# A change to a kernel

A Trainium2 kernel in Tile. Each change is traced through the code before it is run; then its result is given, and at the end why.

## The kernel

This version passes the check below.

~~~python
from contextlib import ExitStack
import concourse.bass as bass
import concourse.tile as tile
from concourse import mybir
from concourse.masks import make_identity
from concourse._compat import with_exitstack
F32 = mybir.dt.float32
I32 = mybir.dt.int32
AF = mybir.ActivationFunctionType
ALU = mybir.AluOpType
AX = mybir.AxisListType
PSUM = bass.MemoryType.PSUM
P = 128
EPS = 1e-5
NEG = -9000000000000000.0
BS = 16
HB = BS // 2
NK = P // BS
GB = 4
GC = 2
NH, DH = 8, 32
NT = 8
def bcast(ap, pos, n):
    dims = [list(d) for d in ap.ap]
    return bass.AP(tensor=ap.tensor, offset=ap.offset, ap=dims[:pos] + [[0, n]] + dims[pos:])
@with_exitstack
def kernel_body(ctx: ExitStack, tc: tile.TileContext, x, adj, w, out):
    nc = tc.nc
    NB = x.shape[0]
    x_t = x.rearrange("b n c -> n b c")
    adj_t = adj.rearrange("b n m -> n b m")
    out_t = out.rearrange("b n c -> n b c")
    const = ctx.enter_context(tc.tile_pool(name="const", bufs=1))
    def cst(name, shape, dtype=F32):
        return const.tile(shape, dtype, tag=name, name=name)
    ident = cst("ident", [P, P])
    make_identity(nc, ident)
    nhalf = cst("nhalf", [P, GB])
    nc.vector.memset(nhalf, -0.5)
    ones_row = cst("ones_row", [1, P])
    nc.vector.memset(ones_row, 1.0)
    def column(name, ap, twice=False):
        t = cst(name, [P, 1])
        n = ap.shape[0]
        src = ap.rearrange("(c o) -> c o", o=1)
        nc.sync.dma_start(t[0:n], src)
        if twice:
            nc.sync.dma_start(t[n : 2 * n], src)
        return t
    b1 = column("b1", w["L0_gnn_b1"], True)
    g1 = column("g1", w["L0_gnn_g1"], True)
    be1 = column("be1", w["L0_gnn_be1"], True)
    bg = column("bg", w["L0_gnn_bg"])
    gg = column("gg", w["L0_gnn_gg"])
    beg = column("beg", w["L0_gnn_beg"])
    qb = column("qb", w["L3_gnn_qb"])
    kb = column("kb", w["L3_gnn_kb"])
    w_slide = cst("w_slide", [P, 55])
    nc.vector.memset(w_slide, 0.0)
    w2_col = w["L0_gnn_W2"].rearrange("u o -> o u")
    nc.sync.dma_start(w_slide[0:64, 23:24], w2_col)
    nc.sync.dma_start(w_slide[64:128, 31:32], w2_col)
    w1T = cst("w1T", [P, 64])
    wgT = cst("wgT", [P, P])
    wtT = cst("wtT", [P, 2, P])
    qwT = cst("qwT", [P, P])
    kwT = cst("kwT", [P, P])
    vwT = cst("vwT", [P, P])
    pwT = cst("pwT", [P, P])
    w1c = cst("w1c", [P, NH, DH])
    f1w = cst("f1w", [P, NH])
    f2bc = cst("f2bc", [P, NH, P])
    w2c = cst("w2c", [P, 2, P])
    g1bc = cst("g1bc", [P, 2, P])
    g2bc = cst("g2bc", [P, 2, P])
    a1bc = cst("a1bc", [P, P])
    a2bc = cst("a2bc", [P, P])
    aT = cst("aT", [P, NT, P])
    bt_row = cst("bt_row", [1, P])
    vb_row = cst("vb_row", [1, P])
    pb_row = cst("pb_row", [1, P])
    b2_row = cst("b2_row", [1, P])
    half_upper = cst("half_upper", [P, P])
    q_avg = cst("q_avg", [P, P])
    with tc.tile_pool(name="wload", bufs=2) as wl, tc.tile_pool(
        name="wps", bufs=2, space=PSUM
    ) as wps:
        def transposed(dst, src):
            n = src.shape[0]
            raw = wl.tile([P, P], F32, tag="raw", name="raw")
            nc.sync.dma_start(raw[0:n, :], src)
            pt = wps.tile([P, P], F32, tag="pt", name="pt")
            nc.tensor.transpose(pt[:, 0:n], raw[0:n, :], ident[0:n, 0:n])
            nc.scalar.copy(dst, pt[:, 0:n])
        transposed(w1T, w["L0_gnn_W1"])
        transposed(wgT, w["L0_gnn_Wg"])
        for s in range(2):
            transposed(wtT[:, s, :], w["L0_gnn_Wt"][:, s * P : (s + 1) * P])
        transposed(qwT, w["L3_gnn_qw"])
        transposed(kwT, w["L3_gnn_kw"])
        transposed(vwT, w["L3_gnn_vw"])
        transposed(pwT, w["L3_gnn_pw"])
        nc.sync.dma_start(w1c, w["L1_gnn_W1"].rearrange("h f d -> f h d"))
        a1b = wl.tile([P, NH, 2 * DH], F32, tag="a1b", name="a1b")
        nc.sync.dma_start(a1b, bcast(w["L1_gnn_a1"], 0, P))
        prod = wl.tile([P, NH, DH], F32, tag="prod", name="prod")
        nc.vector.tensor_tensor(prod, w1c, a1b[:, :, 0:DH], ALU.mult)
        nc.vector.tensor_reduce(f1w, prod, AX.X, ALU.add)
        prod = wl.tile([P, NH, DH], F32, tag="prod", name="prod")
        nc.vector.tensor_tensor(prod, w1c, a1b[:, :, DH : 2 * DH], ALU.mult)
        f2w = wl.tile([P, NH], F32, tag="f2w", name="f2w")
        nc.vector.tensor_reduce(f2w, prod, AX.X, ALU.add)
        nc.vector.tensor_copy(f2bc, bcast(f2w, 2, P))
        nc.sync.dma_start(w2c, w["L1_gnn_W2"].rearrange("(s k) c -> k s c", k=P))
        a2b = wl.tile([P, 2, P], F32, tag="a2b", name="a2b")
        nc.sync.dma_start(a2b, bcast(w["L1_gnn_a2"].rearrange("(s c) -> s c", s=2), 0, P))
        for s, dst in ((0, g1bc), (1, g2bc)):
            prod2 = wl.tile([P, 2, P], F32, tag="prod2", name="prod2")
            nc.vector.tensor_tensor(prod2, w2c, bcast(a2b[:, s, :], 1, 2), ALU.mult)
            gw = wl.tile([P, 2], F32, tag="gw", name="gw")
            nc.vector.tensor_reduce(gw, prod2, AX.X, ALU.add)
            nc.vector.tensor_copy(dst, bcast(gw, 2, P))
        for src, dst in ((w["L2_gnn_a1"], a1bc), (w["L2_gnn_a2"], a2bc)):
            acol = wl.tile([P, 1], F32, tag="acol", name="acol")
            nc.sync.dma_start(acol, src)
            nc.vector.tensor_copy(dst, acol.to_broadcast([P, P]))
        araw = wl.tile([P, P, NT], F32, tag="araw", name="araw", bufs=1)
        nc.sync.dma_start(araw, w["L3_gnn_a"])
        nc.vector.tensor_copy(aT, araw.rearrange("d e t -> d t e"))
        for src, dst in (
            (w["L0_gnn_bt"], bt_row),
            (w["L3_gnn_vb"], vb_row),
            (w["L3_gnn_pb"], pb_row),
        ):
            nc.sync.dma_start(dst, src.rearrange("(o c) -> o c", o=1))
        b2s = wl.tile([1, 1], F32, tag="b2s", name="b2s")
        nc.sync.dma_start(b2s, w["L0_gnn_b2"].rearrange("(o c) -> o c", o=1))
        nc.vector.tensor_copy(b2_row, b2s.to_broadcast([1, P]))
        nc.gpsimd.memset(half_upper, 1.0)
        nc.gpsimd.affine_select(
            out=half_upper, in_=half_upper, compare_op=ALU.is_ge, fill=0.0, base=0,
            pattern=[[1, P]], channel_multiplier=-1,
        )
        hid = wl.tile([P, P], F32, tag="raw", name="hid")
        nc.vector.tensor_scalar(hid, ident, 0.5, None, ALU.mult)
        nc.vector.tensor_tensor(half_upper, half_upper, hid, ALU.subtract)
        for s in range(2):
            nc.vector.tensor_tensor(
                q_avg[:, s * 64 : s * 64 + 64], hid[:, 0:64], hid[:, 64:128], ALU.add
            )
    y_pool = ctx.enter_context(tc.tile_pool(name="y_pool", bufs=1))
    yT = y_pool.tile([P, NB, P], F32, tag="yT", name="yT")
    y_mv = y_pool.tile([P, NB // GB, 2], F32, tag="y_mv", name="y_mv")
    y_sc = cst("y_sc", [P, 1])
    y_bi = cst("y_bi", [P, 1])
    def normalised(pool, xt, G, rs_tag):
        s6 = pool.tile([P, G, 6], F32, tag="ln_s6", name="ln_s6")
        mv = pool.tile([P, G, 2], F32, tag="ln_mv", name="ln_mv")
        for g in range(G):
            nc.vector.bn_stats(s6[:, g, :], xt[:, g, :])
            nc.vector.bn_aggr(mv[:, g, :], s6[:, g, :])
        ve = pool.tile([P, G], F32, tag="ln_ve", name="ln_ve")
        nc.vector.tensor_scalar(ve, mv[:, :, 1], EPS, None, ALU.add)
        rs = pool.tile([P, G], F32, tag="ln_rs", name="ln_rs")
        nc.gpsimd.tensor_tensor(rs, ve, nhalf[:, 0:G], ALU.pow)
        xn = pool.tile([P, G, P], F32, tag="ln_xn", name="ln_xn")
        for g in range(G):
            nc.vector.tensor_scalar(
                xn[:, g, :], xt[:, g, :], mv[:, g, 0:1], rs[:, g : g + 1], ALU.subtract, ALU.mult
            )
        return xn
    def mean_var(pool, groups, pairs, pooled=None):
        def total(values, tag):
            acc = pool.tile([P, 1], F32, tag=tag, name=tag)
            for i, (wt, v) in enumerate(values):
                s = pool.tile([P, 1], F32, tag="mv_s", name="mv_s")
                nc.vector.tensor_reduce(s, v, AX.X, ALU.add)
                if i == 0:
                    nc.vector.tensor_scalar(acc, s, wt, None, ALU.mult)
                else:
                    nc.vector.scalar_tensor_tensor(acc, s, wt, acc, ALU.mult, ALU.add)
            if pooled is None:
                return acc
            pq = pooled.tile([P, 1], F32, tag="pt", name="mv_ps")
            nc.tensor.matmul(pq, q_avg, acc, start=True, stop=True)
            res = pool.tile([P, 1], F32, tag=tag + "q", name=tag + "q")
            nc.vector.tensor_copy(res, pq)
            return res
        mean = total([(wt, m) for wt, m, _ in groups], "mv_m")
        spread = []
        for wt, m, v in groups:
            dev = pool.tile([P, pairs], F32, tag="mv_dev", name="mv_dev")
            nc.vector.tensor_scalar(dev, m, mean, None, ALU.subtract)
            nc.vector.tensor_tensor(dev, dev, dev, ALU.mult)
            nc.vector.tensor_tensor(dev, dev, v, ALU.add)
            spread.append((wt, dev))
        return mean, total(spread, "mv_v")
    def affine(pool, sc, bi, mean, var, bias, gain, shift):
        ve = pool.tile([P, 1], F32, tag="af_ve", name="af_ve")
        nc.vector.tensor_scalar(ve, var, EPS, None, ALU.add)
        rs = pool.tile([P, 1], F32, tag="af_rs", name="af_rs")
        nc.gpsimd.tensor_tensor(rs, ve, nhalf[:, 0:1], ALU.pow)
        nc.vector.tensor_tensor(sc, rs, gain, ALU.mult)
        if bias is None:
            off = pool.tile([P, 1], F32, tag="af_off", name="af_off")
            nc.vector.tensor_scalar(off, mean, -1.0, None, ALU.mult)
        else:
            mb = pool.tile([P, 1], F32, tag="af_mb", name="af_mb")
            nc.vector.tensor_tensor(mb, mean, bias, ALU.add)
            off = pool.tile([P, 1], F32, tag="af_off", name="af_off")
            nc.vector.tensor_tensor(off, bias, mb, ALU.subtract)
        nc.vector.scalar_tensor_tensor(bi, off, sc, shift, ALU.mult, ALU.add)
    with tc.tile_pool(name="h_pool", bufs=1) as h_pool:
        hT = h_pool.tile([P, NB, P], F32, tag="hT", name="hT")
        h_sc = h_pool.tile([P, 1], F32, tag="h_sc", name="h_sc")
        h_bi = h_pool.tile([P, 1], F32, tag="h_bi", name="h_bi")
        def pair_block(dpool, ppool, b, k):
            i0, n = BS * k, P - BS * k
            d = dpool.tile([P, BS * P], F32, tag="d", name="d")
            dv = d[:, 0 : BS * n].rearrange("p (i j) -> p i j", i=BS)
            hb = hT[:, b, :]
            nc.vector.tensor_tensor(
                dv, bcast(hb[:, i0:P], 1, BS), bcast(hb[:, i0 : i0 + BS], 2, n), ALU.subtract
            )
            nc.scalar.activation(dv, dv, AF.Abs)
            ni = HB // 2 if n * HB > 512 else HB
            ph = ppool.tile([P, 2, 512], F32, tag="ph", name="ph")
            for s in range(HB // ni):
                for a in range(2):
                    r0 = HB * a + ni * s
                    nc.tensor.matmul(
                        ph[64 * a : 64 * a + 64, s, 0 : ni * n], w1T, dv[:, r0 : r0 + ni, :],
                        start=True, stop=True,
                    )
            return ph, n, ni
        blocks = [(b, k) for b in range(NB) for k in range(NK)]
        with tc.tile_pool(name="a2", bufs=2) as a2, tc.tile_pool(
            name="a_d", bufs=3
        ) as a_d, tc.tile_pool(name="a_ph", bufs=3, space=PSUM) as a_ph, tc.tile_pool(
            name="a_ps", bufs=2, space=PSUM
        ) as a_ps:
            st = a2.tile([P, 4, NB], F32, tag="st", name="st", bufs=1)
            def load_norm(g):
                b0 = g * GB
                xg = a2.tile([P, GB, P], F32, tag="xg", name="xg")
                nc.sync.dma_start(xg, x_t[:, b0 : b0 + GB, :])
                xn = normalised(a2, xg, GB, "rs")
                pt = a_ps.tile([P, GB, P], F32, tag="pt", name="pt")
                for i in range(GB):
                    nc.tensor.transpose(pt[:, i, :], xn[:, i, :], ident)
                nc.scalar.activation(hT[:, b0 : b0 + GB, :], pt, AF.Relu)
            stats = {}
            n_once = NK
            n_twice = sum(2 if (P - BS * k) * HB > 512 else 1 for k in range(NK - 1))
            def block_stats(b, k, ph, n, ni):
                if k == 0:
                    stats["once"] = a2.tile([P, n_once, 6], F32, tag="once", name="once")
                    stats["twice"] = a2.tile([P, n_twice, 6], F32, tag="twice", name="twice")
                    stats["n"] = 0
                once, twice = stats["once"], stats["twice"]
                ns = HB // ni
                v = ph[:, 0:ns, 0 : ni * n].rearrange("p s (i j) -> p s i j", j=n)
                for s in range(ns):
                    if n > BS:
                        nc.vector.bn_stats(twice[:, stats["n"], :], v[:, s, :, BS:n])
                        stats["n"] += 1
                nc.vector.bn_stats(
                    once[:, k, :], v[:, :, :, 0:BS] if ns > 1 else v[:, 0, :, 0:BS]
                )
                if k == NK - 1:
                    mv = a2.tile([P, 4], F32, tag="mv", name="mv")
                    nc.vector.bn_aggr(mv[:, 0:2], once.rearrange("p a b -> p (a b)"))
                    nc.vector.bn_aggr(mv[:, 2:4], twice.rearrange("p a b -> p (a b)"))
                    nc.vector.tensor_copy(st[:, :, b], mv)
            load_norm(0)
            ahead = pair_block(a_d, a_ph, *blocks[0])
            for i, (b, k) in enumerate(blocks):
                if k == NK // 2 and b % GB == GB // 2 and b // GB + 1 < NB // GB:
                    load_norm(b // GB + 1)
                now = ahead
                if i + 1 < len(blocks):
                    ahead = pair_block(a_d, a_ph, *blocks[i + 1])
                block_stats(b, k, *now)
            share = BS / P
            mean, var = mean_var(
                a2,
                [
                    (share / NB, st[:, 0, :], st[:, 1, :]),
                    ((1.0 - share) / NB, st[:, 2, :], st[:, 3, :]),
                ],
                NB,
                a_ps,
            )
            affine(a2, h_sc, h_bi, mean, var, b1, g1, be1)
        with tc.tile_pool(name="b2", bufs=2) as b2p, tc.tile_pool(
            name="b_d", bufs=2
        ) as b_d, tc.tile_pool(name="b_ph", bufs=2, space=PSUM) as b_ph, tc.tile_pool(
            name="b_s", bufs=2, space=PSUM
        ) as b_s, tc.tile_pool(name="b_ps", bufs=2, space=PSUM) as b_ps:
            uppers = []
            for i in range(2):
                u = b2p.tile([P, GB, P], F32, tag=f"u{i}", name=f"u{i}", bufs=1)
                nc.gpsimd.memset(u, 0.0)
                uppers.append(u)
            scores = {}
            adjs = {}
            def block_scores(b, k, ph, n, ni):
                ns = HB // ni
                zs = b2p.tile([P, HB * P], F32, tag="zs", name="zs")
                zv = zs[:, 0 : HB * n]
                nc.scalar.activation(
                    zv.rearrange("p (s e) -> p s e", s=ns), ph[:, 0:ns, 0 : ni * n],
                    AF.Identity, bias=h_bi, scale=h_sc,
                )
                nc.vector.scalar_tensor_tensor(zv, zv, 0.01, zv, ALU.mult, ALU.max)
                if k == 0:
                    scores[b] = b_s.tile([P, P], F32, tag="sc", name="sc")
                sc = scores[b]
                q = BS * k // 32 * 32
                for r in range(HB):
                    t = BS * k - q + r
                    nc.tensor.matmul(
                        sc[q : q + 32, BS * k : P], w_slide[:, 23 - t : 55 - t],
                        zv[:, r * n : (r + 1) * n],
                        start=BS * k == q and r == 0,
                        stop=BS * (k + 1) == q + 32 and r == HB - 1,
                    )
                if k == NK - 1:
                    u = uppers[b // GB % 2]
                    for q in range(0, P, 32):
                        nc.vector.tensor_tensor(
                            u[q : q + 32, b % GB, q:P], sc[q : q + 32, q:P],
                            half_upper[q : q + 32, q:P], ALU.mult,
                        )
                    del scores[b]
            def attention(g):
                b0 = g * GB
                u = uppers[g % 2]
                flat = "p g j -> p (g j)"
                pz = b_ps.tile([P, GB, P], F32, tag="pb", name="pz")
                for i in range(GB):
                    nc.tensor.matmul(pz[:, i, :], hT[:, b0 + i, :], wgT, start=True, stop=True)
                zg = b2p.tile([P, GB, P], F32, tag="zg", name="zg")
                nc.scalar.copy(zg, pz)
                yield
                negm = b2p.tile([P, GB, P], F32, tag="negm", name="negm")
                nc.vector.tensor_scalar(negm, adjs.pop(g), 0, NEG, ALU.is_le, ALU.mult)
                yield
                pl = b_ps.tile([P, GB, P], F32, tag="pb", name="pl")
                plf = pl.rearrange(flat)
                nc.tensor.matmul(plf, ident, u.rearrange(flat), start=True, stop=False)
                for i in range(GB):
                    nc.tensor.matmul(pl[:, i, :], u[:, i, :], ident, start=False, stop=False)
                nc.tensor.matmul(pl, ones_row, bcast(b2_row, 1, GB), start=False, stop=False)
                nc.tensor.matmul(plf, ident, negm.rearrange(flat), start=False, stop=True)
                yield
                mx = b2p.tile([P, GB], F32, tag="mx", name="mx")
                nc.vector.tensor_reduce(mx, pl, AX.X, ALU.max)
                e = b2p.tile([P, GB, P], F32, tag="e", name="e")
                nc.vector.tensor_tensor(e, pl, bcast(mx, 2, P), ALU.subtract)
                yield
                nc.scalar.activation(e, e, AF.Exp)
                yield
                sm = b2p.tile([P, GB], F32, tag="sm", name="sm")
                nc.vector.tensor_reduce(sm, e, AX.X, ALU.add)
                ri = b2p.tile([P, GB], F32, tag="ri", name="ri")
                nc.vector.reciprocal(ri, sm)
                nc.vector.tensor_tensor(e, e, bcast(ri, 2, P), ALU.mult)
                yield
                pt = b_ps.tile([P, GB, P], F32, tag="pb", name="pt")
                for i in range(GB):
                    nc.tensor.transpose(pt[:, i, :], e[:, i, :], ident)
                yield
                eT = b2p.tile([P, GB, P], F32, tag="eT", name="eT")
                nc.scalar.copy(eT, pt)
                yield
                py = b_ps.tile([P, GB, P], F32, tag="pb", name="py")
                for i in range(GB):
                    nc.tensor.matmul(py[:, i, :], zg[:, i, :], eT[:, i, :], start=True, stop=True)
                yield
                nc.scalar.activation(yT[:, b0 : b0 + GB, :], py, AF.Identity, bias=bg)
                yield
                y6 = b2p.tile([P, GB, 6], F32, tag="y6", name="y6")
                for i in range(GB):
                    nc.vector.bn_stats(y6[:, i, :], yT[:, b0 + i, :])
                nc.vector.bn_aggr(y_mv[:, g, :], y6.rearrange("p a b -> p (a b)"))
            tail = iter(())
            ahead = pair_block(b_d, b_ph, *blocks[0])
            for i, (b, k) in enumerate(blocks):
                if k == 0 and b % GB == 0:
                    adjs[b // GB] = b2p.tile([P, GB, P], I32, tag="adj", name="adj")
                    nc.sync.dma_start(adjs[b // GB], adj_t[:, b : b + GB, :])
                now = ahead
                if i + 1 < len(blocks):
                    ahead = pair_block(b_d, b_ph, *blocks[i + 1])
                block_scores(b, k, *now)
                next(tail, None)
                if k == NK - 1 and b % GB == GB - 1:
                    tail = attention(b // GB)
            for _ in tail:
                pass
            n_parts = NB // GB
            mean, var = mean_var(
                b2p, [(1.0 / n_parts, y_mv[:, :, 0], y_mv[:, :, 1])], n_parts
            )
            affine(b2p, y_sc, y_bi, mean, var, None, gg, beg)
        with tc.tile_pool(name="c2", bufs=2) as c2, tc.tile_pool(name="c3", bufs=3) as c3, tc.tile_pool(
            name="c6", bufs=6
        ) as c6, tc.tile_pool(name="c_ps", bufs=8, space=PSUM) as c_ps:
            flat = "p g j -> p (g j)"
            def psum(name, m=GC):
                return c_ps.tile([P, m, P], F32, tag="ps", name=name)
            def short(m, name, dtype=F32):
                return c2.tile(
                    [P, m, P], dtype, tag=f"tr{m}", name=name, bufs=10 if m == GC else 6
                )
            def transposed_relu(xn):
                pt = psum("pt")
                for g in range(GC):
                    nc.tensor.transpose(pt[:, g, :], xn[:, g, :], ident)
                t = c2.tile([P, GC, P], F32, tag="hT", name="hTc", bufs=3)
                nc.scalar.activation(t, pt, AF.Relu)
                return t
            def exponentials(l, m, src=None):
                src = l if src is None else src
                mx = c3.tile([P, m], F32, tag=f"mx{m}", name="mx")
                nc.vector.tensor_reduce(mx, src, AX.X, ALU.max)
                nc.vector.tensor_tensor(l, src, bcast(mx, 2, P), ALU.subtract)
                nc.scalar.activation(l, l, AF.Exp)
            def leaky(z, m, slope):
                zc = short(m, "zc")
                nc.scalar.copy(zc, z)
                l = short(m, "l")
                nc.vector.scalar_tensor_tensor(
                    l.rearrange(flat), z.rearrange(flat), slope, zc.rearrange(flat),
                    ALU.mult, ALU.max,
                )
                return l
            def transposes(e, m):
                pt = psum("pt", m)
                for g in range(m):
                    nc.tensor.transpose(pt[:, g, :], e[:, g, :], ident)
                eT = short(m, "eT")
                nc.scalar.copy(eT, pt)
                return eT
            def reciprocal_sums(e):
                sm = c3.tile([P, GC], F32, tag="sm", name="sm")
                nc.vector.tensor_reduce(sm, e, AX.X, ALU.add)
                ri = c3.tile([P, GC], F32, tag="ri", name="ri")
                nc.vector.reciprocal(ri, sm)
                return ri
            def elu(xh, ex):
                nc.scalar.activation(ex, xh, AF.Exp)
                nc.vector.tensor_scalar(ex, ex, 1.0, -1.0, ALU.min, ALU.add)
                nc.vector.scalar_tensor_tensor(ex, xh, 0.0, ex, ALU.max, ALU.add)
            def state(name):
                return c6.tile([P, GC, P], F32, tag="xs", name=name)
            loaded = {}
            def load(g):
                b0 = g * GC
                xg = c2.tile([P, GC, P], F32, tag="xg", name="xg")
                nc.sync.dma_start(xg, x_t[:, b0 : b0 + GC, :])
                ad = c2.tile([P, GC, P], I32, tag="adj", name="adj", bufs=3)
                nc.sync.dma_start(ad, adj_t[:, b0 : b0 + GC, :])
                loaded[g] = xg, ad
            def single_head(z, values, after):
                l = leaky(z, GC, 0.2)
                yield
                exponentials(l, GC)
                yield
                ri = reciprocal_sums(l)
                eT = transposes(l, GC)
                yield
                po = psum("po")
                for g in range(GC):
                    nc.tensor.matmul(po[:, g, :], eT[:, g, :], values[:, g, :], start=True, stop=True)
                yield
                xh = short(GC, "xh1")
                nc.vector.tensor_tensor(xh, po, bcast(ri, 2, P), ALU.mult)
                ex = short(GC, "ex1")
                elu(xh.rearrange(flat), ex.rearrange(flat))
                xo = state("xo")
                nc.vector.tensor_tensor(xo, ex, after, ALU.add)
                return xo
            def group(g):
                b0 = g * GC
                xg, ad = loaded.pop(g)
                if g + 1 < NB // GC:
                    load(g + 1)
                negm = c2.tile([P, GC, P], F32, tag="negm", name="negm")
                nc.vector.tensor_scalar(negm, ad, 0, NEG, ALU.is_le, ALU.mult)
                yl = short(GC, "yl")
                nc.scalar.activation(yl, yT[:, b0 : b0 + GC, :], AF.Identity, bias=y_bi, scale=y_sc)
                nc.vector.scalar_tensor_tensor(yl, yl, 0.01, yl, ALU.mult, ALU.max)
                yield
                po = psum("po")
                nc.tensor.matmul(po, ones_row, bcast(bt_row, 1, GC), start=True, stop=False)
                for i in range(GC):
                    nc.tensor.matmul(po[:, i, :], hT[:, b0 + i, :], wtT[:, 0, :], start=False, stop=False)
                    nc.tensor.matmul(
                        po[:, i, :], yl[:, i, :], wtT[:, 1, :], start=False, stop=i == GC - 1
                    )
                yield
                x1 = state("x1")
                nc.vector.tensor_tensor(x1, po, xg, ALU.add)
                xn = normalised(c2, x1, GC, "rs")
                yield
                h1T = transposed_relu(xn)
                x1h = state("x1h")
                nc.vector.scalar_tensor_tensor(
                    x1h.rearrange(flat), xn.rearrange(flat), 0.0, x1.rearrange(flat),
                    ALU.max, ALU.add,
                )
                yield
                vals = c2.tile([P, GC, NH, DH + 1], F32, tag="vals", name="vals", bufs=1)
                nc.gpsimd.memset(vals[:, :, :, DH : DH + 1], 1.0)
                pv = c_ps.tile([P, GC, NH, DH], F32, tag="ps", name="pv")
                for i in range(GC):
                    nc.tensor.matmul(pv[:, i], h1T[:, i, :], w1c, start=True, stop=True)
                nc.vector.tensor_copy(
                    vals.rearrange("p g h d -> p (g h) d")[:, :, 0:DH],
                    pv.rearrange("p g h d -> p (g h) d"),
                )
                xh = c2.tile([P, GC, NH, DH], F32, tag="xh", name="xh", bufs=1)
                yield
                for i in range(GC):
                    pa = c_ps.tile([P, NH, DH + 1], F32, tag="ps", name="pa")
                    for h0 in range(0, NH, 4):
                        z = psum("z", 4)
                        nc.tensor.matmul(
                            z, h1T[:, i, :], bcast(f1w[:, h0 : h0 + 4], 2, P), start=True, stop=False
                        )
                        nc.tensor.matmul(z, ident, bcast(negm[:, i, :], 1, 4), start=False, stop=False)
                        for h in range(4):
                            nc.tensor.matmul(
                                z[:, h, :], f2bc[:, h0 + h, :], h1T[:, i, :], start=False, stop=h == 3
                            )
                        yield
                        l = leaky(z, 4, 0.2)
                        yield
                        exponentials(l, 4)
                        yield
                        eT = transposes(l, 4)
                        yield
                        for h in range(4):
                            nc.tensor.matmul(
                                pa[:, h0 + h, :], eT[:, h, :], vals[:, i, h0 + h, :], start=True, stop=True
                            )
                    ri = c3.tile([P, NH], F32, tag="ri8", name="ri8")
                    nc.vector.reciprocal(ri, pa[:, :, DH])
                    nc.vector.tensor_tensor(xh[:, i], pa[:, :, 0:DH], bcast(ri, 2, DH), ALU.mult)
                    yield
                xc = c2.tile([P, GC, 2, P], F32, tag="xc", name="xc", bufs=1)
                elu(xh.rearrange("p g h d -> p (g h d)"), xc.rearrange("p g s k -> p (g s k)"))
                yield
                pt = c_ps.tile([P, 2, GC, P], F32, tag="ps", name="ptx")
                for s in range(2):
                    for i in range(GC):
                        nc.tensor.transpose(pt[:, s, i, :], xc[:, i, s, :], ident)
                xcT = c2.tile([P, 2, GC, P], F32, tag="xcT", name="xcT", bufs=1)
                nc.scalar.copy(xcT, pt)
                yield
                ph2 = psum("ph2")
                for i in range(GC):
                    for s in range(2):
                        nc.tensor.matmul(
                            ph2[:, i, :], xcT[:, s, i, :], w2c[:, s, :], start=s == 0, stop=s == 1
                        )
                h2 = c2.tile([P, GC, P], F32, tag="v", name="h2", bufs=3)
                nc.vector.tensor_copy(h2, ph2)
                z = psum("z2")
                nc.tensor.matmul(z, ident, negm, start=True, stop=False)
                for s in range(2):
                    nc.tensor.matmul(z, g2bc[:, s, :], xcT[:, s], start=False, stop=False)
                for i in range(GC):
                    for s in range(2):
                        nc.tensor.matmul(
                            z[:, i, :], xcT[:, s, i, :], g1bc[:, s, :],
                            start=False, stop=i == GC - 1 and s == 1,
                        )
                yield
                x2 = yield from single_head(z, h2, x1h)
                xn = normalised(c2, x2, GC, "rs")
                yield
                h2T = transposed_relu(xn)
                hv = c2.tile([P, GC, P], F32, tag="v", name="hv", bufs=3)
                nc.vector.tensor_scalar(hv, xn, 0.0, None, ALU.max)
                yield
                z = psum("z3")
                nc.tensor.matmul(z, ident, negm, start=True, stop=False)
                nc.tensor.matmul(z, a2bc, h2T, start=False, stop=False)
                for i in range(GC):
                    nc.tensor.matmul(z[:, i, :], h2T[:, i, :], a1bc, start=False, stop=i == GC - 1)
                yield
                x3 = yield from single_head(z, hv, x2)
                xn = normalised(c2, x3, GC, "rs")
                yield
                h3T = transposed_relu(xn)
                yield
                sides = []
                for wT, bias, name in ((qwT, qb, "srcT"), (kwT, kb, "dstT")):
                    pp = psum("pp")
                    nc.tensor.matmul(pp, wT, h3T, start=True, stop=True)
                    side = c2.tile([P, GC, P], F32, tag=name, name=name, bufs=1)
                    nc.scalar.activation(side, pp, AF.Identity, bias=bias)
                    sides.append(side)
                srcT, dstT = sides
                pv = psum("pv3")
                nc.tensor.matmul(pv, ones_row, bcast(vb_row, 1, GC), start=True, stop=False)
                for i in range(GC):
                    nc.tensor.matmul(pv[:, i, :], h3T[:, i, :], vwT, start=False, stop=i == GC - 1)
                val = c2.tile([P, GC, P], F32, tag="v", name="val", bufs=3)
                nc.vector.tensor_copy(val, pv)
                yield
                sel = c2.tile([P, GC, P], F32, tag="sel", name="sel", bufs=1)
                for t in range(NT):
                    pp = psum("pp")
                    nc.tensor.matmul(pp, aT[:, t, :], srcT, start=True, stop=True)
                    tt = short(GC, "tt")
                    nc.scalar.copy(tt, pp)
                    if t > 0:
                        is_t = short(GC, "is_t", I32)
                        nc.vector.tensor_scalar(is_t, ad, t, None, ALU.is_equal)
                    yield
                    ps = psum("ps")
                    for i in range(GC):
                        nc.tensor.matmul(ps[:, i, :], tt[:, i, :], dstT[:, i, :], start=True, stop=True)
                    yield
                    if t == 0:
                        nc.vector.tensor_copy(sel, ps)
                    else:
                        nc.vector.copy_predicated(sel, is_t, ps)
                none = short(GC, "none")
                nc.vector.tensor_scalar(none, ad, -1, -3.0e38, ALU.is_equal, ALU.mult)
                nc.vector.scalar_tensor_tensor(sel, sel, 0.2, sel, ALU.mult, ALU.max)
                nc.vector.tensor_tensor(sel, none, sel, ALU.add)
                yield
                exponentials(sel, GC)
                yield
                ri = reciprocal_sums(sel)
                nc.vector.tensor_tensor(sel, sel, bcast(ri, 2, P), ALU.mult)
                yield
                eT = transposes(sel, GC)
                yield
                pv = psum("pv4")
                for i in range(GC):
                    nc.tensor.matmul(pv[:, i, :], val[:, i, :], eT[:, i, :], start=True, stop=True)
                avT = short(GC, "avT")
                nc.scalar.copy(avT, pv)
                yield
                po = psum("po4")
                nc.tensor.matmul(po, ones_row, bcast(pb_row, 1, GC), start=True, stop=False)
                for i in range(GC):
                    nc.tensor.matmul(po[:, i, :], avT[:, i, :], pwT, start=False, stop=i == GC - 1)
                yield
                x4 = state("x4")
                nc.vector.tensor_tensor(x4, po, x3, ALU.add)
                nc.sync.dma_start(out_t[:, b0 : b0 + GC, :], x4)
            load(0)
            half = 36
            running = []
            g = step = 0
            while running or g < NB // GC:
                if g < NB // GC and (step % half == 0 or not running) and len(running) < 2:
                    running.append(group(g))
                    g += 1
                for gen in list(running):
                    try:
                        next(gen)
                    except StopIteration:
                        running.remove(gen)
                step += 1
_WEIGHTS = [
    "L0_gnn_W1", "L0_gnn_b1", "L0_gnn_g1", "L0_gnn_be1", "L0_gnn_W2", "L0_gnn_b2", "L0_gnn_Wg",
    "L0_gnn_bg", "L0_gnn_gg", "L0_gnn_beg", "L0_gnn_Wt", "L0_gnn_bt",
    "L1_gnn_W1", "L1_gnn_a1", "L1_gnn_W2", "L1_gnn_a2",
    "L2_gnn_a1", "L2_gnn_a2",
    "L3_gnn_a", "L3_gnn_qw", "L3_gnn_qb", "L3_gnn_kw", "L3_gnn_kb", "L3_gnn_vw", "L3_gnn_vb",
    "L3_gnn_pw", "L3_gnn_pb",
]
def program(arrays):
    import concourse.bacc as bacc
    nc = bacc.Bacc("TRN2", target_bir_lowering=False, num_devices=1)
    ins, aps = {}, {}
    for name in ["x", "adj"] + _WEIGHTS:
        a = arrays[name]
        ins[f"in_{name}"] = a
        aps[name] = nc.dram_tensor(
            f"in_{name}", a.shape, mybir.dt.from_np(a.dtype), kind="ExternalInput"
        ).ap()
    out = nc.dram_tensor("out_0", arrays["x"].shape, F32, kind="ExternalOutput").ap()
    with tile.TileContext(nc) as tc:
        kernel_body(tc, aps["x"], aps["adj"], aps, out)
    return nc, ins
def kernel(**inputs):
    import numpy as np
    from concourse.bass_utils import run_bass_kernel_spmd
    arrays = {n: np.ascontiguousarray(inputs[n]) for n in ["x", "adj"] + _WEIGHTS}
    nc, ins = program(arrays)
    r = run_bass_kernel_spmd(nc, [ins], core_ids=[0])
    return r.results[0]["out_0"]
~~~

## The check

Each version is built for the chip and then run in the instruction-level simulator with its race detector on. The run must end, and the outputs must be finite and agree with the reference within bounds. A version can fail by a data race, a semaphore race, a deadlock, NaN or inf, wrong values, a read of memory that it has not written, or a refusal by the build. The simulator fills memory that was never written with NaN and refuses most reads of bytes that still belong to an earlier tile. Tile gives a tile its slot at its first write; tiles of one tag take their slots in the order in which the code first writes them, while other ready work may be reordered; a deadlock over slots is found when the kernel is built.

## Change 1, to the kernel above

~~~diff
--- before.py
+++ after.py
@@ -20,6 +20,7 @@
 GC = 2
 NH, DH = 8, 32
 NT = 8
+APART = 14
 def bcast(ap, pos, n):
     dims = [list(d) for d in ap.ap]
     return bass.AP(tensor=ap.tensor, offset=ap.offset, ap=dims[:pos] + [[0, n]] + dims[pos:])
@@ -412,7 +413,7 @@
                 return c_ps.tile([P, m, P], F32, tag="ps", name=name)
             def short(m, name, dtype=F32):
                 return c2.tile(
-                    [P, m, P], dtype, tag=f"tr{m}", name=name, bufs=10 if m == GC else 6
+                    [P, m, P], dtype, tag=f"tr{m}", name=name, bufs=10 if m == GC else 5
                 )
             def transposed_relu(xn):
                 pt = psum("pt")
@@ -512,7 +513,7 @@
                     ALU.max, ALU.add,
                 )
                 yield
-                vals = c2.tile([P, GC, NH, DH + 1], F32, tag="vals", name="vals", bufs=1)
+                vals = c2.tile([P, GC, NH, DH + 1], F32, tag="vals", name="vals", bufs=2)
                 nc.gpsimd.memset(vals[:, :, :, DH : DH + 1], 1.0)
                 pv = c_ps.tile([P, GC, NH, DH], F32, tag="ps", name="pv")
                 for i in range(GC):
@@ -521,7 +522,7 @@
                     vals.rearrange("p g h d -> p (g h) d")[:, :, 0:DH],
                     pv.rearrange("p g h d -> p (g h) d"),
                 )
-                xh = c2.tile([P, GC, NH, DH], F32, tag="xh", name="xh", bufs=1)
+                xh = c2.tile([P, GC, NH, DH], F32, tag="xh", name="xh", bufs=2)
                 yield
                 for i in range(GC):
                     pa = c_ps.tile([P, NH, DH + 1], F32, tag="ps", name="pa")
@@ -612,7 +613,7 @@
                 val = c2.tile([P, GC, P], F32, tag="v", name="val", bufs=3)
                 nc.vector.tensor_copy(val, pv)
                 yield
-                sel = c2.tile([P, GC, P], F32, tag="sel", name="sel", bufs=1)
+                sel = c2.tile([P, GC, P], F32, tag="sel", name="sel", bufs=2)
                 for t in range(NT):
                     pp = psum("pp")
                     nc.tensor.matmul(pp, aT[:, t, :], srcT, start=True, stop=True)
@@ -657,18 +658,13 @@
                 nc.vector.tensor_tensor(x4, po, x3, ALU.add)
                 nc.sync.dma_start(out_t[:, b0 : b0 + GC, :], x4)
             load(0)
-            half = 36
             running = []
             g = step = 0
             while running or g < NB // GC:
-                if g < NB // GC and (step % half == 0 or not running) and len(running) < 2:
+                if g < NB // GC and step % APART == 0:
                     running.append(group(g))
                     g += 1
-                for gen in list(running):
-                    try:
-                        next(gen)
-                    except StopIteration:
-                        running.remove(gen)
+                running = [gen for gen in running if next(gen, False) is None]
                 step += 1
 _WEIGHTS = [
     "L0_gnn_W1", "L0_gnn_b1", "L0_gnn_g1", "L0_gnn_be1", "L0_gnn_W2", "L0_gnn_b2", "L0_gnn_Wg",
~~~

### Trace

1. The hunks, in order.
   - `APART = 14` is a new module constant.
   - `short` drops `tr4` from 6 slots to 5. Each tile is [P, 4, 128] F32, 2048 B per partition.
   - `vals` goes from 1 to 2 slots (2·8·33·4 = 2112 B).
   - `xh` goes from 1 to 2 (2048 B).
   - `sel` goes from 1 to 2 (1024 B).
   - The driver loop loses `half = 36` and `len(running) < 2`. A group now starts at every step with `step % APART == 0`, and finished generators are dropped by `next(gen, False) is None`.

2. Driver semantics. Every `yield` in `group` and `single_head` is bare, so a live generator returns None and stays, while an exhausted one returns False and goes. `running` keeps oldest-first order. With `running` empty and groups left, `step` still advances to the next multiple of 14. This hunk's Python is sound.

3. Chunks of one group, a chunk being the code run by one `next`.
   - Chunks 1–5: yl, po, x1, h1T/x1h, vals.
   - Each `i` takes 2·4 + 1 = 9 yields. z is written in chunks 6, 10, 15 and 19; leaky is one chunk later, exponentials two, transposes three.
   - xc is chunk 24, xcT 25, z2 26; the first `single_head` ends in 31. h2T is 32, z3 33, x3 38, h3T 39, sides and val 40.
   - In the t loop, pp is chunk 41+2t and ps is 42+2t; `none` is chunk 57.
   - sel's transposes are chunk 60 and the final DMA is chunk 63.

   Group g runs chunk c at step 14g + c − 1. Up to five groups overlap, against two before.

4. Space. The change adds 2112 + 2048 + 1024 − 2048 = 3136 B per partition. `hT` and `yT` scale with NB, which is not printed, so no total can be formed.

5. The enlarged tags.
   - `vals` lives over chunks 5–22, 18 steps, so two groups overlap and two slots hold it.
   - `xh` lives over chunks 14–24, so two are enough.
   - `sel` lives over chunks 43–60, so two groups overlap and two slots hold it.
   - `tr4` holds zc and l, then eT, per head block; a younger group at chunk 7 meets an older one at 21. At most about four are live, and each dies in its own short chain. Five suffice.

6. Tags the diff left alone. Is `negm`, with 2 slots, too few?
   - negm2 is first written at step 28, while negm0 is read until chunk 33 of group 0, step 32.
   - The first consumer of negm2 is z in chunk 6 of group 2, step 33, which comes after z3 of group 0.
   - Group 0's chunks 29–33 need nothing from negm2, so negm2 only waits. That closes.

7. Is `srcT`/`dstT`, one slot each, a cycle?
   - Group 1 writes them in chunk 40 (step 53), when group 0 is at chunk 54.
   - Group 0's last reader of srcT is pp t=7 in chunk 55; of dstT it is ps t=7 in chunk 56.
   - Group 1's pp t=0 (step 54) comes after group 0's chunk 55 and needs only srcT. Group 1's first use of dstT is at step 55, after group 0's chunk 56.
   - The fit is tight but acyclic.

8. `v` (3 slots): h2 lives over 26–30, hv 32–37, val 40–61. At phases 32, 46 and 60 exactly three are live. `hT` (3): h1T lives over 4–19, h2T 32–33, h3T 39–40; at phases 4, 18 and 32 three are live. `xs` (6): each group keeps about one state, with a brief second, so five groups fit. These close.

9. `adj` in c2 has `bufs=3`, unchanged. ad(g+1) is loaded in chunk 1 of group g, and ad(g) is read last by `nc.vector.tensor_scalar(none, ad, -1, -3.0e38, ...)` in chunk 57.
   - Its life is 14 + 57 = 71 steps, about five loads at this spacing. With starts 36 apart it was 93 steps, which three slots covered.
   - Order of first writes: ad0 before the loop, ad1 at step 0, ad2 at step 14, ad3 at step 28. ad3 therefore waits for a release. ad0 is freed first, after `none` of group 0 at step 56.
   - A late DMA alone would be only a stall. Does anything that leads to `none` of group 0 need ad3?

10. Group 3 starts at step 42 with `nc.vector.tensor_scalar(negm, ad, 0, NEG, ...)` on ad3.
   - Chunk 6 (step 47) first-writes a `z` of tag `ps` from h1T and f1w. Its second matmul, `nc.tensor.matmul(z, ident, bcast(negm[:, i, :], 1, 4), ...)`, needs negm3, hence ad3.
   - `leaky` (step 48) reads the finished z, and `exponentials` (49) works on its `l`.
   - `transposes` (step 50) makes `pt = psum("pt", m)`, again tag `ps`, whose first write reads that `l`. So pt of group 3 cannot be first written before ad3 has arrived.

11. Group 0 meanwhile is at chunk 51 in step 50, and being older it runs before group 3 within the step.
   - At step 52 it runs chunk 53: `pp = psum("pp")` for t=6, tag `ps`. In code order this comes after pt of group 3, and tiles of one tag are first written in code order, so this pp waits for pt.
   - `nc.scalar.copy(tt, pp)` is the first write of tt, tag `tr2`. `is_t` for t=6 and 7 and `none` follow it in `tr2`, so they wait for tt.
   - They are the remaining readers of ad0. Reordering of ready work cannot help, because these first writes are fixed in tag order.

12. The ring is: ad3's DMA ← release of ad0 ← `none` of group 0 ← tt t=6 (tr2 order) ← pp t=6 ← pt of group 3 (ps order) ← l ← z ← negm3 ← ad3. No ad1 or ad2 release helps: groups 1 and 2 reach chunk 57 at steps 70 and 84, behind the same ps queue. Free PSUM slots do not matter either, since the order is what binds.

13. The ring needs a fourth group, so NB ≥ 8. NB is not printed; the double `uppers` and `load_norm(b // GB + 1)` point to at least two attention groups of four, which gives four c2 groups.

14. The widened buffers hold, and the tight tags of steps 6 to 8 close. The one that fails is `adj`, whose three slots no longer cover a life of about five group starts. The slot cycle is fixed by code order and independent of timing, so it should be met at build, before any value or race matters. The forecast is a deadlock.

Verdict before the run: it deadlocks (chance of passing: 6 in 100).

### Result

The version deadlocked.

~~~text
DeadlockException: Deadlock detected!
Tile adj_32485 (needed by I-32486, InstDMACopy from kernel.py::465) is waiting for a slot of tag 'adj' (without tag= or offset=, a tile's tag is its name) of pool 'c2' (bufs=3); all of that tag's slots are held by adj_32174, adj_32178, adj_32286.
Tile vals_33309 (needed by I-33310, InstMemset from kernel.py::517) is waiting for a slot of tag 'vals' (without tag= or offset=, a tile's tag is its name) of pool 'c2' (bufs=2); all of that tag's slots are held by vals_32582, vals_32912.
Tile xg_33575 (needed by I-33576, InstDMACopy from kernel.py::463) is waiting for a slot of tag 'xg' (without tag= or offset=, a tile's tag is its name) of pool 'c2' (bufs=2); all of that tag's slots are held by xg_32793, xg_33171.
If the tiles on a line above must be live at the same time, raise bufs= for their tag or give some of them another tag.
  line 695, in kernel: nc, ins = program(arrays)
  line 688, in program: with tile.TileContext(nc) as tc:
~~~

## Trying a fix

Step 9 found it: adj_32485 is ad3, and adj_32174, adj_32178 and adj_32286 are ad0 to ad2, filling 'adj' (bufs=3). Steps 10 to 12 close the ring; APART = 14 stretched the overlap. Five slots cover code order; tr2, whose peak is lower, yields space.

~~~diff
--- before.py
+++ after.py
@@ -414,5 +414,5 @@
             def short(m, name, dtype=F32):
                 return c2.tile(
-                    [P, m, P], dtype, tag=f"tr{m}", name=name, bufs=10 if m == GC else 5
+                    [P, m, P], dtype, tag=f"tr{m}", name=name, bufs=7 if m == GC else 5
                 )
             def transposed_relu(xn):
@@ -462,5 +462,5 @@
                 xg = c2.tile([P, GC, P], F32, tag="xg", name="xg")
                 nc.sync.dma_start(xg, x_t[:, b0 : b0 + GC, :])
-                ad = c2.tile([P, GC, P], I32, tag="adj", name="adj", bufs=3)
+                ad = c2.tile([P, GC, P], I32, tag="adj", name="adj", bufs=5)
                 nc.sync.dma_start(ad, adj_t[:, b0 : b0 + GC, :])
                 loaded[g] = xg, ad
~~~

ad(g+5) is loaded in the step of group g's chunk 57, after that older group, so five slots never wait on later code. The tr2 tiles peak at about five by chunk count, below seven. Space changes by +2048 − 3072 = −1024 B per partition. The remaining risks are SBUF size, since NB is unprinted, and a miscount in a tight tag such as v, hT, xs or srcT; each closes on recount, so a pass is likely. Chance of passing: 86 in 100.

The patched version passed the check.

The run confirms that five `adj` slots break the ring with `APART = 14` kept, and that seven `tr2` slots suffice beside them; the patched version was not run on a chip. The patch cures the fault. It gives up three `tr2` slots, so room for work to run ahead between groups. The `tr2` hunk was not tested alone, so its need is not proven.

## Why change 1 failed

The rule that decides the case, that tiles of one tag are first written in code order, comes from the check's text. A prefetched tile may wait for its slot as long as the last use of some tile that holds a slot does not wait for it in turn in any way, such as through data, a slot or the order of first writes in a shared tag. The kernel before the change was protected by its spacing: starts 36 steps apart with two groups at most put the fourth load at step 72, after the first slot's last read at step 56.

On a chip. The build stops while the instructions are being ordered, so no program exists and nothing reaches a chip.

The trace in hindsight. Steps 9 to 12 decided it, and they hold.

Step 5 is false in "`vals` lives over chunks 5–22, 18 steps". The last `pa` matmuls read it in chunk 23, so the life is 19 steps; two slots still cover it.

Step 13's doubt about a fourth group is settled by the message. The `xg` line shows two held tiles and a further wait, all likely loads later than the blocked `adj`, so more than four groups exist. NB itself is still not printed.

The patched version keeps `APART = 14` and one slot each for `srcT` and `dstT`, so its pass agrees with the closings of steps 6 to 8. It also shows that the patched version fits, with 1024 B per partition less than the failing one; step 4's total stays unformed.

To carry over. When generators that share tile tags are started closer together, compare, for each shared tag and above all for one prefetched a group ahead, the step where the first reuse is consumed with the step where the oldest tile is last read. If the consumer comes first, follow the data, the slots and the code order of the other shared tags from that consumer to see whether the last reader waits for it; if it does, and no other slot of the tag can come free, there is a ring.
